# A change to a kernel

A Trainium2 kernel in raw Bass. Each change is traced through the code before it is run; then its result is given, and at the end why.

## The inputs

From the reference program:

~~~python
kernel_name = 'mk_seq_postln_d1_jaxref_r8_e1e9b4'
~~~

The reference program's inputs, by name, type and shape:

~~~text
L0_attn_hidden_states: float32 [4, 1024, 256]
L0_attn_wq: float32 [256, 256]
L0_attn_wk: float32 [256, 64]
L0_attn_wv: float32 [256, 64]
L0_attn_wo: float32 [256, 256]
L0_ffn_gate_w: int32 [1024, 256]
L0_ffn_gate_scale: float32 [1024]
L0_ffn_up_w: int32 [1024, 256]
L0_ffn_up_scale: float32 [1024]
L0_ffn_down_w: int32 [256, 1024]
L0_ffn_down_scale: float32 [256]
~~~

## The kernel

This version passes the check below. Parts that the changes do not touch are left out, as marked.

~~~python
from contextlib import ExitStack
import concourse.bass as bass
from concourse import mybir
B, S, E = 4, 1024, 256
T = B * S
H, HKV, D = 16, 4, 16
G = H // HKV
I = 1024
ZERO_POINT = 128.0
EPS = 1e-5
P = 128
CH = 512
KE = E // P
KI = I // P
HALF = D // 2
PAIRS = B * HKV // 2
UNITS = 2
QH = S // CH
KT = S // P
COMBOS = 3
GROUPS = 2
GROUP = P // GROUPS
ROWS = COMBOS * D
Q_LOADS = 16 * GROUPS * 2
K_LOADS = 16 * GROUPS
K_COMBOS = ((0, 1), (2,))
SHIFT = 2
SHIFTS = 16 * GROUPS * SHIFT
QT = CH // P
MAXES = G * QT * QH
# ... lines 31 to 42 stand in the diff
f32r = mybir.dt.float32r
i32 = mybir.dt.int32
ALU = mybir.AluOpType
ACT = mybir.ActivationFunctionType
AX = mybir.AxisListType
def layer(nc, x, xT, wq, wk, wv, wo, gate_w, gate_scale, up_w, up_scale, down_w, down_scale,
          cos, sin_q, cos_k, sin_k, identity, out):
    ctx = ExitStack()
    with ctx:
        def sb(name, shape, dt=fp32, scope=ctx):
            return scope.enter_context(nc.sbuf_tensor(name, shape, dt))
        def sem(name):
            return ctx.enter_context(nc.semaphore(name))
        q_parts = nc.dram_tensor("q_parts", (B * H, 2, D, S), fp32).ap()
        k_parts = nc.dram_tensor("k_parts", (B, COMBOS * D, HKV, S + CH), fp32).ap()
        sums_d = nc.dram_tensor("sums_d", (UNITS * G, S), fp32).ap()
        inv_d = nc.dram_tensor("inv_d", (UNITS * G, S), fp32).ap()
        v_all = sb("v_all", [P, B * HKV, KT, 2 * D])
        attn = sb("attn", [P, PAIRS, S])
        wo_sb = sb("wo_sb", [P, KE, E])
        wo_h, wo_l = sb("wo_h", [P, KE, E], f32r), sb("wo_l", [P, KE, E], f32r)
        ident = sb("ident", [P, P])
        gate_s, up_s = sb("gate_s", [P, KI]), sb("up_s", [P, KI])
# ... lines 66 to 77 stand in the diff
        gap_h, gap_l = sb("gap_h", [HKV * D, CH], f32r, one), sb("gap_l", [HKV * D, CH], f32r, one)
        high = [sb(f"high{c}", [P, CH], f32r, one) for c in range(2 * QK)]
        low = [sb(f"low{c}", [P, CH], f32r, one) for c in range(2 * QK)]
        one.close()
# ... lines 82 to 100 left out
        above = [sb(f"above{c}", [P, CH], fp32, two) for c in range(2)]
        k_max = [sb(f"k_max{s}", [P, S + CH], f32r, two) for s in range(UNITS)]
        q_sb = [sb(f"q_sb{k}", [P, G // GROUPS, CH], f32r, two) for k in range(HALVES)]
        k_sb = [sb(f"k_sb{s}", [P, S], f32r, two) for s in range(UNITS)]
        probs = [sb(f"probs{c}", [P, G, CH], fp32, two) for c in range(2)]
        block_max = [sb(f"block_max{c}", [P, MAXES], fp32, two) for c in range(2)]
# ... lines 107 to 124 left out
        y = [v_all[:, TT * c:TT * (c + 1)].rearrange("p u t d -> p u (t d)") for c in range(2)]
        three.close()
        pair_bank = [ctx.enter_context(nc.psum_tensor(f"pair_bank{c}", [P, 2, CH], fp32)) for c in range(2)]
# ... lines 128 to 137 stand in the diff
        gap_ready, gap_h_ready, gap_l_ready, gap_stored = (sem(n) for n in ("gap_ready", "gap_h_ready", "gap_l_ready", "gap_stored"))
        memsets, cleared = sem("memsets"), sem("cleared")
        q_loaded = [sem(f"q_loaded{k}") for k in range(HALVES)]
        kmax_loaded = [sem(f"kmax_loaded{s}") for s in range(UNITS)]
        kv_loaded = [sem(f"kv_loaded{s}") for s in range(UNITS)]
        shift_loaded = [sem(f"shift_loaded{k}") for k in range(HALVES)]
        scores_ready, probs_ready, pv_done = sem("scores_ready"), sem("probs_ready"), sem("pv_done")
        above_ready = sem("above_ready")
        ring_ready, ring_used, row_max_ready = sem("ring_ready"), sem("ring_used"), sem("row_max_ready")
# ... lines 147 to 160 left out
        stats2_ready, mv2_ready, eps2_added, rstd2_ready, y_ready = sem("stats2_ready"), sem("mv2_ready"), sem("eps2_added"), sem("rstd2_ready"), sem("y_ready")
        out_stored = [sem(f"out_stored{c}") for c in range(2)]
        xT_v = xT.rearrange("(k p) t -> p k t", p=P)
        x_v = x.rearrange("(c t p) e -> c p t e", p=P, t=TT)
        out_v = out.rearrange("(c t p) e -> c p t e", p=P, t=TT)
        def paired(half, t, r):
# ... lines 167 to 192 stand in the diff
        def stores(slot):
            return 16 * (2 if slot % QK < 2 else COMBOS)
        def each(n, body):
            for i in range(n):
                body(i, i == 0, i == n - 1)
        block = ctx.enter_context(nc.Block())
        @block.sync
        def _(sp):
            def load_q(pair, k):
                s, qh = k // QH, k % QH
                for r in range(GROUPS):
                    head = (UNITS * pair + s) * G + 2 * r
                    src = q_parts[head:head + 2, :, :, qh * CH:(qh + 1) * CH]
                    row = r * GROUP
                    sp.dma_start(q_sb[k][row:row + 2 * D].bitcast(fp32), src.rearrange("j c r t -> (c r) j t")).then_inc(q_loaded[k], 16)
                    sp.dma_start(q_sb[k][row + 2 * D:row + ROWS].bitcast(fp32), src[:, 0].rearrange("j r t -> r j t")).then_inc(q_loaded[k], 16)
            def load_k(dst, pair, s, done):
                width = S + CH if dst is k_max else S
                for r in range(GROUPS):
                    head = UNITS * pair + s
                    src = k_parts[head // HKV, :, head % HKV, 0:width]
# ... lines 214 to 249 stand in the diff
                            if j < 2:
                                dst = q_parts[H * b:H * (b + 1), part, j * HALF:(j + 1) * HALF, cols]
# ... lines 252 to 258 stand in the diff
                    sp.dma_start(dst, buf[0:HKV * D, :].bitcast(fp32)).then_inc(done, 16)
            def store_gap(b):
                for part, buf, ready in ((0, gap_h, gap_h_ready), (1, gap_l, gap_l_ready)):
# ... lines 262 to 271 stand in the diff
                sp.wait_ge(pv_copied, HALVES * pair + k + 1)
                for j in range(G):
                    rows = slice(s * 64 + j * D, s * 64 + (j + 1) * D)
                    sp.dma_start(attn[rows, pair, cols], pv_sb[qh][32 * j:32 * j + D, :]).then_inc(attn_stored[qh], 16)
                sp.dma_start(sums_d[s * G:(s + 1) * G, cols], pv_sb[qh][D::2 * D, :]).then_inc(attn_stored[qh], 16)
# ... lines 277 to 288 left out
            def load_shift(pair, k, split):
                sp.wait_ge(*split)
                for r in range(GROUPS):
                    heads = G // GROUPS * QT
                    for o in range(SHIFT):
                        row = r * GROUP + ROWS + o
# ... lines 295 to 300 stand in the diff
                    if not (first and k == 0):
                        if not last or k == 0:
# ... lines 303 to 359 left out
        def _(pool):
            pool.memset(v_all[:, :, :, D:2 * D], 1.0).then_inc(memsets, 1)
            pool.memset(neg_half[:], -0.5).then_inc(memsets, 1)
# ... lines 363 to 376 stand in the diff
                    pool.wait_ge(*guard)
# ... lines 378 to 407 stand in the diff
            pool.wait_ge(v_used, 2 * B)
            for n, (w, w_h, w_l) in enumerate(((gate_w, gate_h, gate_l), (up_w, up_h, up_l), (down_w, down_h, down_l))):
                flat_h, flat_l = (t[:].rearrange("p k n -> p (k n)") for t in (w_h, w_l))
                rows = w.shape[0] // 2
                for half in range(2):
                    i = 2 * n + half
                    cols = slice(half * I, (half + 1) * I)
# ... lines 415 to 421 left out
                    pool.tensor_scalar(w_f[:], w_raw[:], -ZERO_POINT, None, ALU.add).then_inc(w_cast, 1)
                    pool.wait_ge(w_cast, i + 1)
                    pool.tensor_copy(flat_h[:, cols], w_f[:]).then_inc(w_high, 1)
                    pool.wait_ge(w_high, i + 1)
                    pool.tensor_tensor(flat_l[:, cols], w_f[:], flat_h[:, cols].bitcast(fp32), ALU.subtract).then_inc(w_split, 1)
            pool.wait_ge(weights_loaded, 16 * 5)
            pool.tensor_copy(wo_h[:], wo_sb[:]).then_inc(wo_h_ready, 1)
            pool.wait_ge(wo_h_ready, 1)
            pool.tensor_tensor(wo_l[:], wo_sb[:], wo_h[:].bitcast(fp32), ALU.subtract).then_inc(wo_split, 1)
            def normalize_last(c):
                pool.wait_ge(attn_stored[c], 2 * STORES * PAIRS)
                pool.wait_ge(inv_loaded, 16 * UNITS * G * PAIRS)
                part = attn[:, PAIRS - 1, c * CH:(c + 1) * CH]
                pool.tensor_tensor(part, part, inv_rows[:, c * CH:(c + 1) * CH], ALU.mult).then_inc(norm_done, 1)
# ... lines 436 to 483 left out
            each(B, ffn)
            rsqrt2(2 * B - 1)
# ... lines 486 to 533 stand in the diff
                if kind == 2:
                    return
                bank = entry((half, e))
                qt, i = max_pair(t)
                col = ((GROUPS * r + i) * QT + qt) * QH + kind
                if paired(half, t, r):
# ... lines 540 to 549 stand in the diff
            def split_shift(bank, half, index, guard):
                if guard is not None:
                    dve.wait_ge(*guard)
# ... lines 553 to 564 stand in the diff
                    more = not (last and k >= HALVES - 2)
                    nxt = not (last and k == HALVES - 1)
# ... lines 567 to 578 left out
            def invert(pair, done):
                dve.wait_ge(sums_loaded, 16 * done)
                if not (isinstance(done, int) and done == 1):
                    dve.wait_ge(inv_stored, 16 * (done - 1))
                dve.reciprocal(inv_sums[:], sums[:]).then_inc(inv_ready, 1)
            each(PAIRS, attention)
            dve.wait_ge(w_split, 6)
            for n, w_l in enumerate((gate_l, up_l, down_l)):
                dve.tensor_reduce(low_max[:, n:n + 1], w_l[:].bitcast(fp32), AX.XY, ALU.max, apply_absolute_value=True).then_inc(low_ready, 1)
            dve.wait_ge(weights_loaded, 16 * 5)
            def bn_stats(src, st, ready):
                for t in range(TT):
                    dve.bn_stats(st[:, t, :], src[:, t, :]).then_inc(ready, 1)
            def bn_aggregate(m, st, st_ready, mv, ready, ve, mm, used, added):
                dve.wait_ge(st_ready, TT * m + TT)
# ... lines 594 to 675 left out
            add_x1(2 * B - 1, 1)
            norm2_stats(2 * B - 1, 1)
# ... lines 678 to 710 stand in the diff
                        act.wait_ge(ring_ready, places[key] + 1)
# ... lines 712 to 721 stand in the diff
                    act.activation(x1T_h[c][:, k, :], ring_bank[k][:], ACT.Copy).then_inc(x1T_h_ready, 1)
            def copy_pv(n, k, guard):
# ... lines 724 to 743 left out
            def apply_norm(m, src, dst, r, off, ready, done):
                act.wait_ge(ready, m + 1)
                for t in range(TT):
                    act.activation(dst[:, t, :], src[:, t, :], ACT.Identity, bias=off[:, t:t + 1], scale=r[:, t:t + 1]).then_inc(done, 1)
            def norm1_apply(m, c):
                if m > 1:
                    act.wait_ge(sum_ready, m - 1)
                apply_norm(m, x_res[c], x1[c], rstd, offset, offset_ready, x1_ready)
            def norm2_apply(m, c):
                apply_norm(m, y[c], y[c], rstd2, offset2, offset2_ready, y_ready)
            each(PAIRS, attention)
            act.wait_ge(weights_loaded, 16 * 5)
            act.activation(table_carrier[:], neg_half[:, 0:1], ACT.Silu)
            copy_pv(HALVES * PAIRS - 1, HALVES - 1, (attn_stored[(HALVES - 1) % QH], 2 * STORES * PAIRS - STORES))
            def hid_high(n, it):
                act.wait_ge(hid_ready, n + 1)
                act.activation(hid_h[:, it, :], hid[it % 2][:], ACT.Copy).then_inc(hid_h_ready, 1)
            def ffn(b, first, last):
# ... lines 762 to 779 left out
            norm2_apply(2 * B - 2, 0)
            norm2_apply(2 * B - 1, 1)
# ... lines 782 to 835 stand in the diff
                    pe.wait_ge(pv_copied, n)
                for j in range(G):
                    ins = pe.matmul(pv_bank[32 * j:32 * j + 2 * D, :], v_all[:, head, t, :], probs[t % 2][:, 2 * (j % 2) + j // 2, :],
                                    start=(t == 0), stop=(t == KT - 1))
                ins.then_inc(pv_done, 1)
# ... lines 841 to 866 left out
            def attention(p, first, last):
                for k in range(HALVES):
# ... lines 869 to 873 left out
                    for t in range(KT):
# ... lines 875 to 879 left out
                        if t == 0 and more:
                            pe.wait_ge(q_loaded[x], Q_LOADS * p + (Q_LOADS if k < 2 else 2 * Q_LOADS))
                            if k % QH == 0:
                                pe.wait_ge(kmax_loaded[x // QH], K_LOADS * p + (K_LOADS if k < 2 else 2 * K_LOADS))
                        def scores(pr):
# ... lines 885 to 891 stand in the diff
                        def maxima(i):
                            if more:
                                max_block(n + 2, 4 * t + i)
# ... lines 895 to 983 left out
def kernel(**inputs):
    import numpy as np
    import concourse.bacc as bacc
    from concourse.bass_utils import run_bass_kernel_spmd
# ... lines 988 to 993 stand in the diff
        "xT": flat.T,
        "wq": by_half(a["L0_attn_wq"]),
        "wk": a["L0_attn_wk"].reshape(E, HKV, D).transpose(0, 2, 1).reshape(E, HKV * D),
# ... lines 997 to 1002 left out
        "down_w": a["L0_ffn_down_w"].T,
# ... lines 1004 to 1011 stand in the diff
    nc = bacc.Bacc("TRN2", target_bir_lowering=False, num_devices=1)
    args = [nc.dram_tensor(n, v.shape, mybir.dt.from_np(v.dtype), kind="ExternalInput").ap() for n, v in arrays.items()]
    out = nc.dram_tensor("out", (T, E), fp32, kind="ExternalOutput").ap()
# ... lines 1015 to 1017 left out
~~~

## The check

Each version is built for the chip and then run in the instruction-level simulator with its race detector on. The run must end, and the outputs must be finite and agree with the reference within bounds. A version can fail by a data race, a semaphore race, a deadlock, NaN or inf, wrong values, a read of memory that it has not written, or a refusal by the build. The simulator fills memory that was never written with NaN and refuses most reads of bytes that still belong to an earlier tile.

## Change 1, to the kernel above

~~~diff
--- before.py
+++ after.py
@@ -31,12 +31,16 @@
 RING = MAXES + 1
 BANKS = 3
 EARLY = 5
+FIRST = 5
+HOOKS = 6
+BLOCKS = 2 * B
+HALF_UNITS = 2 * UNITS * KT
 MIXED = (0, 2, 4, 6)
 PER = UNITS * G * S // P
 HALVES = UNITS * QH
 STORES = 16 * (G + 1)
 QK = 3
-PARTS = (2, 4, 7)
+PARTS = (3, 4, 7)
 LAG = 2
 TT = CH // P
 fp32 = mybir.dt.float32
@@ -66,12 +70,13 @@
         down_s = sb("down_s", [P, E])
         neg_half = sb("neg_half", [P, TT])
         one = ExitStack()
-        x_in = [sb(f"x_in{c}", [P, KE, CH], fp32, one) for c in range(2)]
+        x_in = [attn[:, m, :].rearrange("p (k c) -> p k c", k=KE) for m in range(BLOCKS)]
         wq_sb, wk_sb, wv_sb = (sb(n, [P, KE, w], fp32, one) for n, w in (("wq_sb", E), ("wk_sb", HKV * D), ("wv_sb", HKV * D)))
         cos_sb, sinq_sb = sb("cos_sb", [P, S], fp32, one), sb("sinq_sb", [P, S], fp32, one)
-        cosk_sb, sink_sb = sb("cosk_sb", [HKV * D, S], fp32, one), sb("sink_sb", [HKV * D, S], fp32, one)
-        by_cos = [sb(f"by_cos{c}", [P, CH], fp32, one) for c in range(2)]
-        by_sin = [sb(f"by_sin{c}", [P, CH], fp32, one) for c in range(2)]
+        cosk_sb, sink_sb = sb("cosk_sb", [P, CH], fp32, one), sb("sink_sb", [P, CH], fp32, one)
+        by_cos = [sb(f"by_cos{c}", [P, CH], fp32, one) for c in range(QK)]
+        by_sin = [sb(f"by_sin{c}", [P, CH], fp32, one) for c in range(QK)]
+        v_rows = [sb(f"v_rows{c}", [P, CH], fp32, one) for c in range(2)]
         rotated = [sb(f"rotated{c}", [P, CH], fp32, one) for c in range(QK)]
         rotated_k = [rotated[QK - 1], sb("rotated_k1", [P, CH], fp32, one)]
         gap = sb("gap", [HKV * D, CH], fp32, one)
@@ -128,10 +133,13 @@
         ring_bank = [ctx.enter_context(nc.psum_tensor(f"ring_bank{c}", [P, CH], fp32)) for c in range(BANKS)]
         pv_bank = ctx.enter_context(nc.psum_tensor("pv_bank", [P, CH], fp32))
         sum_bank = [pv_bank, ring_bank[2]]
+        q_bank = [pair_bank[0][:, 0, :], pair_bank[0][:, 1, :], pair_bank[1][:, 0, :]]
+        early_bank = [ring_bank[0][:], ring_bank[1][:], pair_bank[1][:, 1, :]]
+        k_bank, vt_bank = ring_bank[2], pv_bank
         proj_loaded, consts_loaded = sem("proj_loaded"), sem("consts_loaded")
         weights_loaded = sem("weights_loaded")
-        x_loaded = [sem(f"x_loaded{c}") for c in range(2)]
-        proj_ready, qk_used, v_used = sem("proj_ready"), sem("qk_used"), sem("v_used")
+        x_loaded = [sem(f"x_loaded{m}") for m in range(BLOCKS)]
+        proj_ready, v_used, v_rows_ready = sem("proj_ready"), sem("v_used"), sem("v_rows_ready")
         parts_ready, rot_ready, hi_ready = sem("parts_ready"), sem("rot_ready"), sem("hi_ready")
         lo_ready = [sem(f"lo_ready{j}") for j in range(QK)]
         stored = [sem(f"stored{c}") for c in range(2 * QK)]
@@ -167,26 +175,46 @@
             return half < 2 or (r == 0 and t in MIXED)
         def blocks(half, t):
             return [(r, (2 if paired(half, t, r) else 0) if i == 0 else 1) for i in range(2) for r in range(GROUPS)]
-        by_act, places, splits = [], {}, {}
-        def place(key, act):
-            places[key] = len(by_act)
-            by_act.append(act)
-        for n in range(-2, HALVES * PAIRS):
+        readers, places = [], {}
+        def place(key, reader):
+            places[key] = len(readers)
+            readers.append(reader)
+        def step(i):
+            half, t = divmod(i // 2, KT)
+            return [(half, 4 * t + 2 * (i % 2) + r) for r in range(GROUPS)]
+        early = {(n, h): [] for n in range(BLOCKS + 1) for h in range(HOOKS)}
+        for b in range(B):
+            early[2 * b + 2, 1].append(("v", b))
+        for i in range(HALF_UNITS):
+            n, h = divmod(FIRST * HOOKS + i, HOOKS)
+            where = early[(n, h) if n < BLOCKS else (BLOCKS, HOOKS - 1)]
+            if i == 2 * KT + 3:
+                where.append((0, "split"))
+            where.extend(step(i))
+        for n in range(BLOCKS + 1):
+            for h in range(HOOKS):
+                for key in early[n, h]:
+                    place(key, "v" if key[0] == "v" else "max" if key[1] == "split" else ("above" if blocks(key[0], key[1] // 4)[key[1] % 4][1] == 2 else "max"))
+        early_entries = len(readers)
+        for n in range(HALVES * PAIRS):
             for t in range(KT):
                 for e in range(4):
-                    if n > -2 and t == 1 and e == 1 and n + 1 < HALVES * PAIRS:
-                        place((n + 1, "split"), False)
+                    if t == 1 and e == 1 and n + 1 < HALVES * PAIRS:
+                        place((n + 1, "split"), "max")
                     if n + 2 < HALVES * PAIRS:
-                        place((n + 2, 4 * t + e), blocks(n + 2, t)[e][1] == 2)
+                        place((n + 2, 4 * t + e), "above" if blocks(n + 2, t)[e][1] == 2 else "max")
+        ring_taken = {"max": (ring_used, 1), "above": (above_ready, 1), "v": (v_used, 2)}
         def taken(pos):
-            part = by_act[:pos + 1]
-            return (above_ready, sum(part)) if by_act[pos] else (ring_used, len(part) - sum(part))
+            done, each_time = ring_taken[readers[pos]]
+            return done, each_time * readers[:pos + 1].count(readers[pos])
         def taken_through(key):
+            return ring_used, readers[:places[key] + 1].count("max")
+        def bank_of(key):
             pos = places[key]
-            return ring_used, pos + 1 - sum(by_act[:pos + 1])
+            return early_bank[pos % BANKS] if pos < early_entries else ring_bank[pos % BANKS][:]
         last_reader = {}
         for (half, e), pos in places.items():
-            if e != "split" and by_act[pos]:
+            if readers[pos] == "above":
                 last_reader[taken(pos)[1]] = taken(places[half, e + GROUPS])
         def max_pair(t):
             return t % QT, t // QT
@@ -214,36 +242,42 @@
                     sp.dma_start(dst[s][r * GROUP:r * GROUP + ROWS].bitcast(fp32), src).then_inc(done[s], 16)
             def load_kv(pair, s):
                 load_k(k_sb, pair, s, kv_loaded)
-            def load_x(b, c):
-                sp.dma_start(x_in[c][:], xT_v[:, :, bass.ds(b * S + c * CH, CH)]).then_inc(x_loaded[c], 16)
-            load_x(0, 0)
+            def load_x(m):
+                sp.dma_start(x_in[m], xT_v[:, :, m * CH:(m + 1) * CH]).then_inc(x_loaded[m], 16)
+            load_x(0)
             for dst, src in ((wq_sb, wq), (wk_sb, wk), (wv_sb, wv)):
                 sp.dma_start(dst[:], src.rearrange("(k p) n -> p k n", p=P)).then_inc(proj_loaded, 16)
-            for dst, src in ((cos_sb, cos), (sinq_sb, sin_q), (cosk_sb, cos_k), (sink_sb, sin_k)):
+            for dst, src in ((cos_sb, cos), (sinq_sb, sin_q)):
                 sp.dma_start(dst[:], src).then_inc(consts_loaded, 16)
-            load_x(0, 1)
-            for dst, src in ((ident, identity), (wo_sb, wo.rearrange("(k p) n -> p k n", p=P)), (gate_s, gate_scale),
+            load_x(1)
+            for dst, src in ((cosk_sb, cos_k), (sink_sb, sin_k)):
+                sp.dma_start(dst[:], src).then_inc(consts_loaded, 16)
+            for m in range(2, BLOCKS):
+                load_x(m)
+                if m == 3:
+                    sp.dma_start(ident[:], identity).then_inc(weights_loaded, 16)
+            for dst, src in ((wo_sb, wo.rearrange("(k p) n -> p k n", p=P)), (gate_s, gate_scale),
                              (up_s, up_scale), (down_s, down_scale)):
                 sp.dma_start(dst[:], src).then_inc(weights_loaded, 16)
             def projections(b, first, last):
-                if last:
-                    for slot in range(2 * QK):
-                        sp.wait_ge(stored[slot], stores(slot))
-                    sp.wait_ge(gap_stored, 16 * COMBOS)
-                    sp.wait_ge(v_used, 2)
-                    sp.wait_ge(memsets, 18)
-                    load_k(k_max, 0, 0, kmax_loaded)
-                    for k in range(QH):
-                        load_q(0, k)
-                    load_kv(0, 0)
-                    load_k(k_max, 0, 1, kmax_loaded)
-                    load_q(0, QH)
                 for c in range(2):
                     cols = slice(c * CH, (c + 1) * CH)
-                    if not last:
-                        sp.wait_ge(proj_ready, 8 * b + 4 * c + 4)
-                        load_x(b + 1, c)
                     for j in range(QK):
+                        if j == 2 and c == 0 and not first:
+                            store_gap(b - 1)
+                        if b == 1 and c == 1 and j == 1:
+                            for slot in range(2 * QK):
+                                sp.wait_ge(stored[slot], stores(slot))
+                            sp.wait_ge(gap_stored, 16 * COMBOS)
+                            sp.wait_ge(memsets, 6)
+                            load_k(k_max, 0, 0, kmax_loaded)
+                            load_q(0, 0)
+                        if b == 2 and c == 0 and j == 1:
+                            load_q(0, 1)
+                            load_kv(0, 0)
+                        if b == 2 and c == 1 and j == 1:
+                            load_k(k_max, 0, 1, kmax_loaded)
+                            load_q(0, QH)
                         slot = QK * c + j
                         for part, buf, ready, count in ((0, high, hi_ready, 2 * QK * b + slot + 1), (1, low, lo_ready[j], 2 * b + c + 1)):
                             sp.wait_ge(ready, count)
@@ -252,7 +286,6 @@
                                 sp.dma_start(dst, buf[slot][:].bitcast(fp32)).then_inc(stored[slot], 16)
                             else:
                                 store_k(part, b, cols, buf[slot], stored[slot])
-                store_gap(b)
             def store_k(part, b, cols, buf, done):
                 for combo in K_COMBOS[part]:
                     dst = k_parts[b, combo * D:(combo + 1) * D, :, cols].rearrange("r h t -> (r h) t")
@@ -262,10 +295,7 @@
                     sp.wait_ge(ready, b + 1)
                     store_k(part, b, slice(S, S + CH), buf, gap_stored)
             each(B, projections)
-            for slot in range(2 * QK):
-                sp.wait_ge(stored[slot], stores(slot) * B)
-            sp.wait_ge(gap_stored, 16 * COMBOS * B)
-            sp.wait_ge(v_used, 2 * B)
+            store_gap(B - 1)
             def store_pv(pair, k):
                 s, qh = k // QH, k % QH
                 cols = slice(qh * CH, (qh + 1) * CH)
@@ -295,6 +325,10 @@
                         dst = q_sb[k][row:row + 1].rearrange("o j (q p) -> o (j q) p", p=P)
                         sp.dma_start(dst.bitcast(fp32), shift[k % 2][r * heads:(r + 1) * heads, o, :].bitcast(fp32)).then_inc(shift_loaded[k], 16)
             load_shift(0, 0, taken_through((0, "split")))
+            for slot in range(2 * QK):
+                sp.wait_ge(stored[slot], stores(slot) * B)
+            sp.wait_ge(gap_stored, 16 * COMBOS * B)
+            sp.wait_ge(v_used, 2 * B)
             def attention(p, first, last):
                 for k in range(HALVES):
                     n = HALVES * p + k
@@ -363,14 +397,8 @@
             pool.wait_ge(memsets, 2)
             for s in range(UNITS):
                 for r in range(GROUPS):
-                    upper = slice(r * GROUP + GROUP // 2, (r + 1) * GROUP)
-                    pool.memset(k_sb[s][upper].bitcast(fp32), -1.0).then_inc(memsets, 1)
-                    pool.memset(k_max[s][upper].bitcast(fp32), 0.0).then_inc(memsets, 1)
-            for k in range(HALVES):
-                for r in range(GROUPS):
-                    upper = slice(r * GROUP + GROUP // 2, (r + 1) * GROUP)
-                    pool.memset(q_sb[k][upper].bitcast(fp32), 0.0).then_inc(memsets, 1)
-            pool.wait_ge(memsets, 18)
+                    pool.memset(k_sb[s][r * GROUP + GROUP // 2:(r + 1) * GROUP].bitcast(fp32), -1.0).then_inc(memsets, 1)
+            pool.wait_ge(memsets, 6)
             def low_part(n, slot, j, guard):
                 rows = P if j < 2 else HKV * D
                 if guard is not None:
@@ -378,30 +406,28 @@
                 pool.wait_ge(hi_ready, n + 1)
                 src = rotated[j] if j < 2 else rotated_k[slot // QK]
                 pool.tensor_tensor(low[slot][0:rows], src[0:rows], high[slot][0:rows].bitcast(fp32), ALU.subtract).then_inc(lo_ready[j], 1)
-            def projections(b, first, last):
-                for c in range(2):
-                    for j in range(QK):
-                        n = 2 * QK * b + QK * c + j
-                        slot = QK * c + j
-                        rows = P if j < 2 else HKV * D
-                        pool.wait_ge(parts_ready, PARTS[-1] * (2 * b + c) + PARTS[j])
-                        if not (first and c == 0):
-                            pool.wait_ge(lo_ready[j], 2 * b + c)
-                        if j == QK - 1 and not first:
-                            pool.wait_ge(gap_ready, b)
-                        dst = rotated[j] if j < 2 else rotated_k[c]
-                        pool.tensor_tensor(dst[0:rows], by_cos[slot % 2][0:rows], by_sin[slot % 2][0:rows],
-                                           ALU.add if j else ALU.subtract).then_inc(rot_ready, 1)
-                        if j == 0 and c:
-                            low_part(n - 1, QK - 1, QK - 1, None if first else (stored[QK - 1], stores(QK - 1) * b))
-                        if j == 0 and c == 0 and not first:
-                            low_part(n - 1, 2 * QK - 1, QK - 1, None)
-                        if j == 2:
-                            low_part(n - 1, slot - 1, 1, None if first else (stored[slot - 1], stores(slot - 1) * b))
-                if not first:
-                    pool.wait_ge(stored[2 * QK - 1], stores(QK - 1) * b)
-            each(B, projections)
-            low_part(2 * QK * B - 1, 2 * QK - 1, QK - 1, None)
+            def rotate(m, j):
+                b, c = divmod(m, 2)
+                rows = P if j < 2 else HKV * D
+                pool.wait_ge(parts_ready, PARTS[-1] * m + PARTS[j])
+                if m:
+                    pool.wait_ge(lo_ready[j], m if j < 2 else m - 1)
+                if j == QK - 1 and b:
+                    pool.wait_ge(gap_ready, b)
+                dst = rotated[j] if j < 2 else rotated_k[c]
+                pool.tensor_tensor(dst[0:rows], by_cos[j][0:rows], by_sin[j][0:rows], ALU.add if j else ALU.subtract).then_inc(rot_ready, 1)
+            def low_of(m, j):
+                b, c = divmod(m, 2)
+                slot = QK * c + j
+                low_part(QK * m + j, slot, j, (stored[slot], stores(slot) * b) if b else None)
+            for m in range(BLOCKS):
+                rotate(m, 0)
+                if m:
+                    low_of(m - 1, 2)
+                rotate(m, 1)
+                low_of(m, 1)
+                rotate(m, 2)
+            low_of(BLOCKS - 1, 2)
             for slot in range(2 * QK):
                 pool.wait_ge(stored[slot], stores(slot) * B)
             pool.wait_ge(gap_stored, 16 * COMBOS * B)
@@ -486,48 +512,43 @@
         @block.vector
         def _(dve):
             dve.wait_ge(consts_loaded, 16 * 4)
-            def projections(b, first, last):
-                for c in range(2):
-                    cols = slice(c * CH, (c + 1) * CH)
-                    for j in range(QK):
-                        n = 2 * QK * b + QK * c + j
-                        slot = (QK * c + j) % 2
-                        if j == 2 and c == 0 and not first:
-                            key_gap(b - 1)
-                        if j < 2:
-                            dve.wait_ge(proj_ready, 8 * b + 4 * c + 2)
-                            if not (first and QK * c + j < 2):
-                                dve.wait_ge(rot_ready, n - 1)
-                            dve.tensor_tensor(by_cos[slot][:], pair_bank[c][:, j, :], cos_sb[:, cols], ALU.mult).then_inc(parts_ready, 1)
-                            dve.tensor_tensor(by_sin[slot][:], pair_bank[c][:, 1 - j, :], sinq_sb[:, cols], ALU.mult).then_inc(parts_ready, 1)
-                        else:
-                            rows, mid = HKV * D, HKV * HALF
-                            src = ring_bank[c][0:rows, :]
-                            dve.wait_ge(proj_ready, 8 * b + 4 * c + 3)
-                            dve.wait_ge(rot_ready, n - 1)
-                            dve.tensor_tensor(by_cos[slot][0:rows], src, cosk_sb[0:rows, cols], ALU.mult).then_inc(parts_ready, 1)
-                            dve.tensor_tensor(by_sin[slot][0:mid], src[mid:rows], sink_sb[mid:rows, cols], ALU.mult).then_inc(parts_ready, 1)
-                            dve.tensor_tensor(by_sin[slot][mid:rows], src[0:mid], sink_sb[0:mid, cols], ALU.mult).then_inc(parts_ready, 1)
-                        if j == QK - 1:
-                            if not first:
-                                dve.wait_ge(stored[QK * c], stores(0) * b)
-                            dve.wait_ge(hi_ready, n - 1)
-                            dve.tensor_tensor(low[QK * c][:], rotated[0][:], high[QK * c][:].bitcast(fp32), ALU.subtract).then_inc(lo_ready[0], 1)
+            for c in range(2):
+                dve.memset(block_max[c][:], -3.0e38).then_inc(cleared, 1)
+            dve.wait_ge(cleared, 2)
+            def rotary_q(m, j):
+                cols = slice((m % 2) * CH, (m % 2 + 1) * CH)
+                dve.wait_ge(proj_ready, 4 * m + j + 1)
+                if m and j == 0:
+                    dve.wait_ge(rot_ready, QK * (m - 1) + 2)
+                src = q_bank[(2 * m + j) % 3]
+                products = [(by_cos[j], cos_sb), (by_sin[1 - j], sinq_sb)]
+                for dst, table in products if j == 0 else products[::-1]:
+                    dve.tensor_tensor(dst[:], src, table[:, cols], ALU.mult).then_inc(parts_ready, 1)
+            def rotary_k(m):
+                at, rows, mid = HKV * D * (m % 2), HKV * D, HKV * HALF
+                dve.wait_ge(proj_ready, 4 * m + 3)
+                if m:
+                    dve.wait_ge(rot_ready, QK * m)
+                dve.tensor_tensor(by_cos[2][0:rows], k_bank[at:at + rows, :], cosk_sb[at:at + rows, :], ALU.mult).then_inc(parts_ready, 1)
+                dve.tensor_tensor(by_sin[2][0:mid], k_bank[at + mid:at + rows, :], sink_sb[at + mid:at + rows, :], ALU.mult).then_inc(parts_ready, 1)
+                dve.tensor_tensor(by_sin[2][mid:rows], k_bank[at:at + mid, :], sink_sb[at:at + mid, :], ALU.mult).then_inc(parts_ready, 1)
+            def low_first(m):
+                b, c = divmod(m, 2)
+                if b:
+                    dve.wait_ge(stored[QK * c], stores(0) * b)
+                dve.wait_ge(hi_ready, QK * m + 1)
+                dve.tensor_tensor(low[QK * c][:], rotated[0][:], high[QK * c][:].bitcast(fp32), ALU.subtract).then_inc(lo_ready[0], 1)
             def key_gap(b):
                 dve.wait_ge(rot_ready, 2 * QK * (b + 1))
                 if b:
                     dve.wait_ge(gap_stored, 16 * COMBOS * b)
                 dve.tensor_tensor(gap[:], rotated_k[0][0:HKV * D], rotated_k[1][0:HKV * D], ALU.subtract).then_inc(gap_ready, 1)
+            def gap_low(b):
                 dve.wait_ge(gap_h_ready, b + 1)
                 dve.tensor_tensor(gap_l[:], gap[:], gap_h[:].bitcast(fp32), ALU.subtract).then_inc(gap_l_ready, 1)
-            each(B, projections)
-            key_gap(B - 1)
-            for c in range(2):
-                dve.memset(block_max[c][:], -3.0e38).then_inc(cleared, 1)
-            dve.wait_ge(cleared, 2)
             def entry(key):
                 dve.wait_ge(ring_ready, places[key] + 1)
-                return ring_bank[places[key] % BANKS]
+                return bank_of(key)
             def take_max(half, e):
                 t = e // 4
                 r, kind = blocks(half, t)[e % 4]
@@ -540,10 +561,10 @@
                     sem_above, count = taken(places[half, e - GROUPS])
                     dve.wait_ge(sem_above, count)
                     buf = above[(count - 1) % 2]
-                    dve.tensor_tensor_reduce(out=buf[:], in0=bank[:], in1=buf[:], scale=1.0, scalar=-3.0e38, op0=ALU.add, op1=ALU.max,
+                    dve.tensor_tensor_reduce(out=buf[:], in0=bank, in1=buf[:], scale=1.0, scalar=-3.0e38, op0=ALU.add, op1=ALU.max,
                                              accum_out=block_max[half % 2][:, col:col + 1]).then_inc(ring_used, 1)
                 else:
-                    dve.reduce_max(block_max[half % 2][:, col:col + 1], bank[:], axis=AX.X).then_inc(ring_used, 1)
+                    dve.reduce_max(block_max[half % 2][:, col:col + 1], bank, axis=AX.X).then_inc(ring_used, 1)
             def row_maxima(half):
                 dve.wait_ge(*taken_through((half, MAXES - 1)))
                 dve.tensor_reduce(row_max[half % 2][:], block_max[half % 2][:].rearrange("p (r k) -> p r k", k=QH), AX.X, ALU.max).then_inc(row_max_ready, 1)
@@ -553,12 +574,36 @@
                 dve.tensor_copy(shift[half % 2][:, 0, :], bank[0:G * QT, 0:P]).then_inc(shift_h_ready, 1)
                 dve.wait_ge(shift_h_ready, index + 1)
                 dve.tensor_tensor(shift[half % 2][:, 1, :], bank[0:G * QT, 0:P], shift[half % 2][:, 0, :].bitcast(fp32), ALU.subtract).then_inc(ring_used, 1)
-            for half in range(2):
-                for e in range(MAXES):
-                    if (half, e) == (1, EARLY):
-                        split_shift(entry((0, "split")), 0, 0, None)
+            def early_maxima(n, h):
+                for key in early[n, h]:
+                    if key[0] == "v":
+                        continue
+                    half, e = key
+                    if e == "split":
+                        split_shift(entry(key), 0, 0, None)
+                        continue
                     take_max(half, e)
-                row_maxima(half)
+                    if e == MAXES - 1:
+                        row_maxima(half)
+            for m in range(BLOCKS):
+                early_maxima(m, 0)
+                rotary_q(m, 0)
+                early_maxima(m, 1)
+                early_maxima(m, 2)
+                rotary_q(m, 1)
+                early_maxima(m, 3)
+                if m % 2 == 0 and m:
+                    key_gap(m // 2 - 1)
+                early_maxima(m, 4)
+                rotary_k(m)
+                if m % 2 == 0 and m:
+                    gap_low(m // 2 - 1)
+                low_first(m)
+                early_maxima(m, 5)
+            key_gap(B - 1)
+            gap_low(B - 1)
+            for h in range(HOOKS):
+                early_maxima(BLOCKS, h)
             def attention(p, first, last):
                 for k in range(HALVES):
                     n = HALVES * p + k
@@ -678,33 +723,34 @@
             norm2_aggregate(2 * B - 1)
         @block.scalar
         def _(act):
-            def projections(b, first, last):
+            def high_part(m, j):
+                b, c = divmod(m, 2)
+                slot = QK * c + j
+                rows = P if j < 2 else HKV * D
+                act.wait_ge(rot_ready, QK * m + j + 1)
+                if b:
+                    act.wait_ge(stored[slot], stores(slot) * b)
+                src = rotated[j] if j < 2 else rotated_k[c]
+                act.activation(high[slot][0:rows], src[0:rows], ACT.Copy).then_inc(hi_ready, 1)
+            def copy_v_rows(b):
+                act.wait_ge(proj_ready, 8 * b + 8)
+                if b > 1:
+                    act.wait_ge(ring_ready, places["v", b - 2] + 1)
+                act.activation(v_rows[b % 2][:], vt_bank[:], ACT.Copy).then_inc(v_rows_ready, 1)
+            def take_v(b):
+                act.wait_ge(memsets, 1)
+                act.wait_ge(ring_ready, places["v", b] + 1)
                 for c in range(2):
-                    for j in range(QK):
-                        n = 2 * QK * b + QK * c + j
-                        slot = QK * c + j
-                        rows = P if j < 2 else HKV * D
-                        act.wait_ge(rot_ready, n + 1)
-                        if not first:
-                            act.wait_ge(stored[slot], stores(slot) * b)
-                        src = rotated[j] if j < 2 else rotated_k[c]
-                        act.activation(high[slot][0:rows], src[0:rows], ACT.Copy).then_inc(hi_ready, 1)
-                        if j == 1 and c == 0 and not first:
-                            gap_high(b - 1)
-                        if j == 1:
-                            act.wait_ge(proj_ready, 8 * b + 4 * c + 4)
-                            act.wait_ge(memsets, 1)
-                            dst = v_all[:, bass.ds(HKV * b, HKV), c * TT:(c + 1) * TT, 0:D].rearrange("p h t d -> p t h d")
-                            act.activation(dst, sum_bank[c][:, 0:TT * HKV * D].rearrange("p (t h d) -> p t h d", t=TT, h=HKV), ACT.Copy).then_inc(v_used, 1)
+                    dst = v_all[:, HKV * b:HKV * (b + 1), c * TT:(c + 1) * TT, 0:D].rearrange("p h t d -> p t h d")
+                    src = bank_of(("v", b)).rearrange("p (t x) -> p t x", t=TT)[:, :, HKV * D * (1 - c):HKV * D * (2 - c)]
+                    act.activation(dst, src.rearrange("p t (h d) -> p t h d", h=HKV), ACT.Copy).then_inc(v_used, 1)
             def gap_high(b):
                 act.wait_ge(gap_ready, b + 1)
                 if b:
                     act.wait_ge(gap_stored, 16 * COMBOS * b)
                 act.activation(gap_h[:], gap[:], ACT.Copy).then_inc(gap_h_ready, 1)
-            each(B, projections)
-            gap_high(B - 1)
-            def difference(half, t):
-                for e in range(2):
+            def difference(half, t, entries=(0, 1)):
+                for e in entries:
                     r, kind = blocks(half, t)[e]
                     if kind == 2:
                         key = (half, 4 * t + e)
@@ -712,10 +758,35 @@
                         count = taken(places[key])[1]
                         if count > 2:
                             act.wait_ge(*last_reader[count - 2])
-                        act.activation(above[(count - 1) % 2][:], ring_bank[places[key] % BANKS][:], ACT.Relu).then_inc(above_ready, 1)
-            for half in range(2):
-                for t in range(KT):
-                    difference(half, t)
+                        act.activation(above[(count - 1) % 2][:], bank_of(key), ACT.Relu).then_inc(above_ready, 1)
+            def early_takes(n, h):
+                for key in early[n, h]:
+                    if key[0] == "v":
+                        take_v(key[1])
+                    elif key[1] != "split" and key[1] % 4 < 2:
+                        difference(key[0], key[1] // 4, (key[1] % 4,))
+            for m in range(BLOCKS):
+                if m % 2 == 0 and m:
+                    copy_v_rows(m // 2 - 1)
+                early_takes(m, 0)
+                early_takes(m, 1)
+                if m:
+                    high_part(m - 1, 2)
+                early_takes(m, 2)
+                early_takes(m, 3)
+                high_part(m, 0)
+                early_takes(m, 4)
+                if m % 2 == 0 and m:
+                    gap_high(m // 2 - 1)
+                high_part(m, 1)
+                early_takes(m, 5)
+            copy_v_rows(B - 1)
+            early_takes(BLOCKS, 0)
+            early_takes(BLOCKS, 1)
+            high_part(BLOCKS - 1, 2)
+            gap_high(B - 1)
+            for h in range(2, HOOKS):
+                early_takes(BLOCKS, h)
             def split_x1T(m, c):
                 for k in range(KE):
                     act.wait_ge(x1T_ready, 2 * m + k + 1)
@@ -782,54 +853,78 @@
         @block.tensor
         def _(pe):
             pe.wait_ge(proj_loaded, 16 * 3)
-            def projections(b, first, last):
-                for c in range(2):
-                    pe.wait_ge(x_loaded[c], 16 * b + 16)
-                    for j in range(QK):
-                        if not first:
-                            pe.wait_ge(parts_ready, PARTS[-1] * (2 * b + c - 2) + (PARTS[1] if j < 2 else PARTS[2]))
-                        dst = pair_bank[c][:, j, :] if j < 2 else ring_bank[c][0:HKV * D, :]
-                        w = wq_sb[:, :, j * P:(j + 1) * P] if j < 2 else wk_sb[:]
-                        for k in range(KE):
-                            ins = pe.matmul(dst, w[:, k, :], x_in[c][:, k, :], start=(k == 0), stop=(k == KE - 1))
-                        ins.then_inc(proj_ready, 1)
-                    if not first:
-                        pe.wait_ge(v_used, 2 * b + c - 1)
-                    for t in range(TT):
-                        for k in range(KE):
-                            ins = pe.matmul(sum_bank[c][:, t * HKV * D:(t + 1) * HKV * D], x_in[c][:, k, t * P:(t + 1) * P], wv_sb[:, k, :],
-                                            start=(k == 0), stop=(k == KE - 1))
-                    ins.then_inc(proj_ready, 1)
-            each(B, projections)
-            pe.wait_ge(parts_ready, PARTS[-1] * 2 * B)
-            pe.wait_ge(v_used, 2 * B)
-            pe.wait_ge(weights_loaded, 16 * 5)
-            pe.wait_ge(memsets, 18)
             def free_bank(key):
                 pos = places[key]
                 if pos >= BANKS:
                     pe.wait_ge(*taken(pos - BANKS))
-                return ring_bank[pos % BANKS]
+                return bank_of(key)
             def max_block(half, e):
                 bank = free_bank((half, e))
                 k, t = half % HALVES, e // 4
                 qt, i = max_pair(t)
                 r, kind = blocks(half, t)[e % 4]
-                rows = slice(r * GROUP, (r + 1) * GROUP)
-                pe.matmul(bank[:], q_sb[k][rows, i, qt * P:(qt + 1) * P], k_max[k // QH][rows, kind * CH:(kind + 1) * CH],
+                rows = slice(r * GROUP, r * GROUP + ROWS)
+                pe.matmul(bank, q_sb[k][rows, i, qt * P:(qt + 1) * P], k_max[k // QH][rows, kind * CH:(kind + 1) * CH],
                           start=True, stop=True).then_inc(ring_ready, 1)
             def transpose_max(half):
                 pe.wait_ge(row_max_ready, half + 1)
                 bank = free_bank((half, "split"))
                 pe.transpose(bank[0:G * QT, 0:P], row_max[half % 2][:], ident[:]).then_inc(ring_ready, 1)
-            for k in range(2):
-                pe.wait_ge(q_loaded[k], Q_LOADS)
+            def transpose_v(b):
+                pe.wait_ge(v_rows_ready, b + 1)
+                bank = free_bank(("v", b))
+                for t in range(TT):
+                    ins = pe.transpose(bank[:, t * P:(t + 1) * P], v_rows[b % 2][:, t * P:(t + 1) * P], ident[:])
+                ins.then_inc(ring_ready, 1)
+            def early_work(n, h):
+                for key in early[n, h]:
+                    if key[0] == "v":
+                        pe.wait_ge(weights_loaded, 16)
+                        transpose_v(key[1])
+                    elif key[1] == "split":
+                        transpose_max(key[0])
+                    else:
+                        if key[1] == 0:
+                            pe.wait_ge(q_loaded[key[0]], Q_LOADS)
+                            pe.wait_ge(kmax_loaded[0], K_LOADS)
+                        max_block(*key)
+            def project_q(m, j, k):
+                i = 2 * m + j
+                if k == 0 and i >= 3:
+                    before, which = divmod(i - 3, 2)
+                    pe.wait_ge(parts_ready, PARTS[-1] * before + 2 + 2 * which)
+                ins = pe.matmul(q_bank[i % 3], wq_sb[:, k, j * P:(j + 1) * P], x_in[m][:, k, :], start=(k == 0), stop=(k == KE - 1))
+                if k == KE - 1:
+                    ins.then_inc(proj_ready, 1)
+            def project_kv(m, k):
+                b, c = divmod(m, 2)
+                k_at, v_at = HKV * D * c, HKV * D * (1 - c)
                 if k == 0:
-                    pe.wait_ge(kmax_loaded[0], K_LOADS)
-                for e in range(MAXES):
-                    if (k, e) == (1, EARLY):
-                        transpose_max(0)
-                    max_block(k, e)
+                    if b:
+                        pe.wait_ge(parts_ready, PARTS[-1] * (m - 1))
+                        pe.wait_ge(v_rows_ready, b)
+                k_ins = pe.matmul(k_bank[k_at:k_at + HKV * D, :], wk_sb[:, k, :], x_in[m][:, k, :], start=(k == 0), stop=(k == KE - 1))
+                v_ins = pe.matmul(vt_bank[v_at:v_at + HKV * D, :], wv_sb[:, k, :], x_in[m][:, k, :], start=(k == 0), stop=(k == KE - 1))
+                if k == KE - 1:
+                    k_ins.then_inc(proj_ready, 1)
+                    v_ins.then_inc(proj_ready, 1)
+            for m in range(BLOCKS):
+                pe.wait_ge(x_loaded[m], 16)
+                for j in range(2):
+                    for k in range(KE):
+                        project_q(m, j, k)
+                        early_work(m, KE * j + k)
+                for k in range(KE):
+                    project_kv(m, k)
+                    early_work(m, 2 * KE + k)
+            for h in range(HOOKS):
+                early_work(BLOCKS, h)
+            pe.wait_ge(parts_ready, PARTS[-1] * BLOCKS)
+            pe.wait_ge(v_used, 2 * B)
+            pe.wait_ge(weights_loaded, 16 * 5)
+            pe.wait_ge(memsets, 6)
+            for pos in range(early_entries - BANKS, early_entries):
+                pe.wait_ge(*taken(pos))
             def pv(g, n, k, t, first_use):
                 head = 2 * (n // HALVES) + k // QH
                 if t == 0 and not first_use:
@@ -885,7 +980,7 @@
                             if not (first and k == 0 and t == 0):
                                 pe.wait_ge(probs_ready, 2 * g + pr - 1)
                             for r in range(GROUPS):
-                                rows = slice(r * GROUP, (r + 1) * GROUP)
+                                rows = slice(r * GROUP, r * GROUP + ROWS + SHIFT)
                                 ins = pe.matmul(pair_bank[pr][:, r, :], k_sb[s][rows, t * P:(t + 1) * P], q_sb[k][rows, pr, :],
                                                 start=True, stop=True)
                             ins.then_inc(scores_ready, 1)
@@ -988,6 +1083,7 @@
     a = {n: np.asarray(v) for n, v in inputs.items()}
     cos, sin = rope_tables(np)
     by_half = lambda w: w.reshape(E, -1, 2, HALF).transpose(0, 2, 1, 3).reshape(E, -1)
+    by_block = lambda table: np.concatenate([table[:, 0:CH], table[:, CH:S]])
     flat = a["L0_attn_hidden_states"].reshape(T, E)
     arrays = {
         "x": flat,
@@ -1004,8 +1100,8 @@
         "down_scale": np.broadcast_to(a["L0_ffn_down_scale"], (P, E)),
         "cos": np.tile(cos, (P // HALF, 1)),
         "sin_q": np.tile(sin, (P // HALF, 1)),
-        "cos_k": np.tile(np.repeat(cos, HKV, axis=0), (2, 1)),
-        "sin_k": np.repeat(np.concatenate([sin, -sin]), HKV, axis=0),
+        "cos_k": by_block(np.tile(np.repeat(cos, HKV, axis=0), (2, 1))),
+        "sin_k": by_block(np.repeat(np.concatenate([sin, -sin]), HKV, axis=0)),
         "identity": np.eye(P, dtype=np.float32),
     }
     arrays = {n: np.ascontiguousarray(v) for n, v in arrays.items()}
~~~

### Trace

1. Hunks in order.
   - Constants: `FIRST`, `HOOKS`, `BLOCKS`=8, `HALF_UNITS`=32, `PARTS` (3,4,7).
   - SBUF: `x_in` becomes eight views of `attn`; `cosk_sb`/`sink_sb` become [128,512]; `by_cos`/`by_sin` become three each; `v_rows` is new.
   - PSUM: `q_bank`, `early_bank`, `k_bank`, `vt_bank` are aliases of the eight banks. `x_loaded` has one semaphore per block, `v_rows_ready` is new, `qk_used` is gone.
   - Schedule: `readers`, `early`, `taken`, `bank_of`.
   - SP: all x loads are issued up front, `ident` goes ahead of the other weights, and the pair-0 loads move to b=1 and b=2.
   - Pool: memsets shrink to six; `rotate` and `low_of` are restructured.
   - DVE, ACT, PE: projections are interleaved with early maxima, and V is projected transposed and turned back by PE. Matmul rows are trimmed to 48 and 50.
   - Host: `by_block` reshapes the K tables.

2. SBUF aliasing. Is `attn` overwritten while it still serves as `x_in`? `store_pv` waits on `pv_copied`, which follows pv matmuls issued on PE after every projection; the Trainium skill says matmuls complete in program order. `attn[:, m, :]` is 1024 = 2*512 elements, so the view fits. Scope `one` was 74752 bytes per partition; it loses 8192 (`x_in`) and 4096 (tables) and gains 4096 (`by_*`) and 4096 (`v_rows`), giving 70656. If allocation is stack-like, the old start-time memset of `k_max` required it to lie at 74752 or above. `above` is the 4096 bytes before it, so at 70656 or above, clear of `one`. The homes of `row_max` and `shift` are in omitted lines.

3. Trimmed rows. `max_block` reads rows r*64..r*64+47, all loaded by `load_q` and `load_k`. Scores read 50 rows: q rows 48 and 49 come from `load_shift`, and k rows 48 and 49 keep the -1.0 memset. Memsets count 2+4=6, matching `wait_ge(memsets, 6)`. The removed q and `k_max` memsets have no remaining reader in the printed lines.

4. Q rotation. For j=0 DVE writes `by_cos[0]`, `by_sin[1]` (parts 7m+1, 7m+2); for j=1 `by_sin[0]`, then `by_cos[1]` (7m+3, 7m+4). `rotate(m,0)` needs 7m+3 and `rotate(m,1)` 7m+4, so each finds both its products. Reuse: `rotary_q(m,0)` waits `rot_ready` 3(m-1)+2, after both rotations of m-1. `project_q` for i=3 waits parts 2 (the two reads of i=0), for i=4 waits 4, for i=15 (i-3=12, before=6, which=0) waits 44, the j=0 reads of m=6. These close.

5. K and V banks. m=0 writes K at partitions 0-63 and V at 64-127; m=1 swaps. At m=2 PE waits parts 7, `rotary_k(0)`, and `v_rows_ready` 1. PE writing K of m=1 while DVE reads K of m=0 touches one bank in different quadrants, which the Trainium skill measures as clean. After transposition, `HKV * D * (1 - c)` selects the V columns of half c. `copy_v_rows(b)` waits `8 * b + 8`, exactly the V increment of m=2b+1. The host tables place half c at partition 64c, matching `at`.

6. Ring. Early entries begin with V at (2,1) and (4,1); maxima run from (5,0), two per hook up to (7,5) and the rest in (8,5), with V of b=2 also at (6,1). Half 0 ends at i=15, hook (7,3). The split is in (8,5), after it, so `row_max_ready` 1 has a producer. Is there a cycle at (6,1)? Its three entries need positions taken in (5,5) and (6,0); ACT and DVE reach those before needing anything PE issues later. ACT's reuse of `above` at an even hook waits for readers at the preceding odd hook, which DVE reaches first. No cycle is found.

7. Rotation chain. ACT `high_part(m,0)` needs `rotate(m,0)`, which needs `rotary_q(m,1)`, placed before DVE's hook 3. `gap_high` needs `key_gap`, which waits `rot_ready` 3m, and those rotations belong to m-1. `rotate(2b,2)` waits `gap_ready` b, so `rotated_k[0]` is not overwritten before the subtraction. PE at (5,0) waits for `q_loaded[0]`; SP issues that at b=1, c=1, j=1, needing b=0 stores and `gap_low(0)`, already reached at m=2. This ordering has no loop.

8. Stores and reload. At b=1, c=1, j=1 SP has also issued b=1 stores on some of the same semaphores. Can those meet `wait_ge(stored[slot], stores(slot))`? Each b=1 high write first waits for the full b=0 count on that slot, and its store follows `hi_ready`. The full b=0 count is therefore already there, so this closes.

9. The new partial wait on weights. SP issues `sp.dma_start(ident[:], identity).then_inc(weights_loaded, 16)` inside the x loop at m=3. After `load_x(4)` to `load_x(7)` come four more DMAs with `.then_inc(weights_loaded, 16)`: `wo_sb`, `gate_s`, `up_s`, `down_s`. The printed lines put no SP wait between them, so all five may be in flight on one semaphore, totalling 80. Every earlier wait on it asked for `16 * 5`. The new one, in `early_work`, is `pe.wait_ge(weights_loaded, 16)`, followed by `transpose_v(0)`, which reads `ident[:]`. Does 16 mean that `ident` landed?

10. The Trainium skill says completion is not FIFO per issuing engine, and that with two DMAs in flight on one semaphore, a wait for the first one's count can be met by the other's engine increments. `gate_s` and the others could supply some of the 16 while part of `ident` is unwritten. Could a different PE wait order it? `proj_loaded`, `x_loaded[m]`, `parts_ready` and `v_rows_ready` carry no increment from the `ident` DMA. The four `load_x` calls between are issues only; they give time but no order. The `16 * 5` wait on PE comes after the `early_work` loops, hence after `transpose_v(0)` and `transpose_max(0)`. Nothing closes the suspicion.

11. Contrast with the neighbours: `proj_loaded` is awaited at 48 of three DMAs, `consts_loaded` at 64 of four, `q_loaded[k]` at the full `Q_LOADS`, and each `x_loaded[m]` has one DMA. Only `weights_loaded` is awaited at a partial sum of unordered DMAs.

12. Weighing. Data layout, bank reuse and the engine cycles traced close on the printed lines. The wait for 16 on `weights_loaded` can be met by increments of other DMAs, present on every schedule as an unordered set of increments and met early, at PE block m=2. The dependent read of `ident` would also be a data race, but the ambiguity sits in the wait itself. A detector that treats one queue's completions as ordered would let it pass. The forecast is a semaphore race.

Verdict before the run: it fails with a semaphore race (chance of passing: 27 in 100).

### Result

The version failed with a semaphore race.

~~~text
SemaphoreRace: PE (I-6819) waits for semaphore $102 weights_loaded >= 16, which can be met by SP (I-63) (incremented it to 16) and also by SP (I-71) (incremented it to 80): on hardware the wait may pass after either.
~~~

## Trying a fix

Steps 9 and 10 found this fault: I-63 is the `ident` load counted to 16, I-71 the last weight load reaching 80, and I-6819 is PE's wait for 16. The four later loads must be ordered behind `ident`; an SP wait keeps every `16 * 5` wait valid.

~~~diff
--- before.py
+++ after.py
@@ -257,4 +257,5 @@
                 if m == 3:
                     sp.dma_start(ident[:], identity).then_inc(weights_loaded, 16)
+            sp.wait_ge(weights_loaded, 16)
             for dst, src in ((wo_sb, wo.rearrange("(k p) n -> p k n", p=P)), (gate_s, gate_scale),
                              (up_s, up_scale), (down_s, down_scale)):
~~~

When SP waits for 16, only the `ident` load has been issued on `weights_loaded`, so the count can come from it alone. The four other loads then increment after those counted increments, and PE's wait becomes unambiguous. The total stays 80. SP waits on a DMA that depends on nothing later, so no cycle arises. The remaining risk is a second fault hidden behind this one, in the moved loads or the left-out buffer lines. Chance of passing: 77 in 100.

The patched version passed the check.

The run confirms that the SP wait clears the message and that no second fault shows in the simulator; the patched version was not run on a chip. The patch cures the fault but over-orders: all SP issues after the wait lose their overlap with the `ident` load. "The four later loads must be ordered behind `ident`" is too strong: a semaphore for `ident` alone, with the `16 * 5` waits lowered, would also do.

## Why change 1 failed

The Trainium skill's DMA page gives the rule: completion is not FIFO per issuing engine, so DMAs in flight on one semaphore can fill one another's count. Before the change, the printed waits asked for the full `16 * 5`, which no partial mix could meet. A chip is exposed: the page reports stale reads from such sharing on trn2, and here V could be transposed against a partly loaded identity (not run).

The trace in hindsight. Steps 9 and 10 decided it, and they hold. The result settles step 12's doubt for this wait: the detector does not take these five loads' increments of `weights_loaded` as ordered, although they are on one queue. Step 12's dependent data race on `ident` is closed in the patched version as well, since PE's wait for 16 now stands for `ident` before the first transpose. The patched version keeps the layout, bank and ring schedule of steps 2 to 8, so those closures agree with its simulator pass. Step 2 rested on left-out lines for `row_max` and `shift` and on stack-like allocation.

To carry over. When a change adds an earlier wait for only part of a semaphore's total, list every increment of that semaphore that the wait does not count, and see that each is ordered after the wait or after the increments that the wait counts; 16 out of 80 does not name the first DMA issued.
